# A change to a kernel

A Trainium2 kernel in raw Bass. Each change is traced through the code before it is run; then its result is given, and at the end why.

## The inputs

From the reference program:

~~~python
kernel_name = 'mk_gnn_preln_d4_gnn_r64_a2ced2'
~~~

The reference program's inputs, by name, type and shape:

~~~text
x: float32 [100000, 64]
src: int32 [50000]
dst: int32 [50000]
edge_attr_32: float32 [50000, 32]
edge_type_8: int32 [50000]
edge_weight1: float32 [50000, 1]
L0_gnn_W: float32 [64, 64]
L0_gnn_b: float32 [64]
L1_gnn_weight: float32 [8, 64, 64]
L2_gnn_q1_w: float32 [64, 64]
L2_gnn_q1_b: float32 [64]
L2_gnn_k1_w: float32 [64, 64]
L2_gnn_k1_b: float32 [64]
L2_gnn_v1_w: float32 [64, 64]
L2_gnn_v1_b: float32 [64]
L2_gnn_e1_w: float32 [32, 64]
L2_gnn_s1_w: float32 [64, 64]
L2_gnn_s1_b: float32 [64]
L2_gnn_q2_w: float32 [64, 64]
L2_gnn_q2_b: float32 [64]
L2_gnn_k2_w: float32 [64, 64]
L2_gnn_k2_b: float32 [64]
L2_gnn_v2_w: float32 [64, 64]
L2_gnn_v2_b: float32 [64]
L2_gnn_e2_w: float32 [32, 64]
L2_gnn_s2_w: float32 [64, 64]
L2_gnn_s2_b: float32 [64]
L2_gnn_skip_w: float32 [128, 64]
L2_gnn_skip_b: float32 [64]
L3_gnn_W1: float32 [64, 32]
L3_gnn_b1: float32 [32]
L3_gnn_W2: float32 [32, 64]
L3_gnn_b2: float32 [64]
~~~

## The kernel

This version passes the check below. Parts that the changes do not touch are left out, as marked.

~~~python
import numpy as np
import concourse.bass as bass
from concourse import mybir
from contextlib import ExitStack
fp32 = mybir.dt.float32
i32 = mybir.dt.int32
bf16 = mybir.dt.bfloat16
fp16 = mybir.dt.float16
ALU = mybir.AluOpType
ACT = mybir.ActivationFunctionType
AXX = mybir.AxisListType.X
P = 128
D = 64
# ... lines 14 to 19 stand in the diff
CHUNK = P * J
STEPS = 49
NP = STEPS * CHUNK
LAST = N - (STEPS - 1) * CHUNK
LAST_FULL, LAST_REST = LAST // P, LAST % P
B = 8
T = STEPS * B
TILES = NP // P
SPARE = 2 * B
PITCH = TILES + SPARE
SLOTS = 4
DEEP = 6
COLS = STEPS * J
HUGE = 3.0e38
S = 16
STAIRS = 74 * S
SLOT = 128
BLOCKS = STAIRS // S
QUARTERS = 4
WIDE = QUARTERS * P
RUNS = T // QUARTERS
# ... lines 41 to 45 left out
        self.number, self.slot, self.nth = number, slot, nth
def pipeline(eng, *stages, slots=2, oldest_first=False, order=None):
    if order is None:
        order = [(d, stage) for d, stage in enumerate(stages) if stage is not None]
# ... lines 50 to 57 left out
    end = STEPS // slots * slots
# ... lines 59 to 66 left out
def written_out(*stages, slots=2, order=None):
    if order is None:
        order = list(enumerate(stages))
    for c in range(STEPS + max(d for d, _ in order)):
        for d, stage in order:
            if 0 <= c - d < STEPS:
                stage(Batch(c - d, (c - d) % slots, (c - d) // slots + 1))
def columns(table, b):
    return table[:, b.number * B:(b.number + 1) * B]
def nothing(b):
    pass
class Link:
    def __init__(self, eng, sem):
        self.eng, self.sem, self.n = eng, sem, 0
    def __call__(self, ins):
        self.n += 1
        ins.then_inc(self.sem, 1)
        self.eng.wait_ge(self.sem, self.n)
# ... lines 85 to 91 stand in the diff
        self.g = g
        self.nc, self.name, self.stack, self.sems = nc, name, ExitStack(), []
    def __enter__(self):
        return self
# ... lines 96 to 99 left out
                def _(sp):
                    for sem in self.sems:
                        sp.sem_clear(sem)
        return self.stack.__exit__(*e)
    def sb(self, name, shape, dt=fp32):
        return self.stack.enter_context(self.nc.sbuf_tensor(f"{self.name}_{name}", shape, dt))
    def ps(self, name, shape, dt=fp32):
        return self.stack.enter_context(self.nc.psum_tensor(f"{self.name}_{name}", shape, dt))
    def sem(self, name):
        if (self.name, name) in DMA_SIGNALS or name.rstrip("0123456789") in DMA_SIGNALS:
            return self.g.keeper.enter_context(self.nc.semaphore(f"{self.name}_{name}"))
        self.sems.append(self.stack.enter_context(self.nc.semaphore(f"{self.name}_{name}")))
        return self.sems[-1]
def held(eng, sem, value, passed):
    eng.wait_ge(sem, value)
    eng.sem_inc(passed, 1)
def once_past(eng, sem, b, back):
    if not (isinstance(b.number, int) and b.number < back):
        eng.wait_ge(sem, b.number - (back - 1))
def spread(ap, width):
    return ap.unsqueeze(2).to_broadcast([ap.shape[0], ap.shape[1], width])
def each_group(row, groups):
    return row.unsqueeze(1).to_broadcast([row.shape[0], groups, row.shape[1]])
def grouped(ap, width):
    return ap.rearrange("p (g f) -> p g f", f=width)
# ... lines 125 to 127 left out
def build(nc, a, out):
    with ExitStack() as ctx:
# ... lines 130 to 137 left out
        g.passed = ctx.enter_context(nc.semaphore("passed"))
# ... lines 139 to 151 left out
        g.ident = keep("ident", [P, P])
# ... lines 153 to 163 left out
        with ExitStack() as early:
            def brief(name, shape, dt=fp32):
                return early.enter_context(nc.sbuf_tensor(name, shape, dt))
            g.zeros = brief("zeros", [P, 1024])
            g.dummy_row = brief("dummy_row", [P, 1])
            g.dst_rows = brief("dst_rows", [P, T], i32)
            g.dis = brief("dis", [P, COLS])
            g.dst_wide = brief("dst_wide", [P, WIDE])
            g.goes_on = brief("goes_on", [P, WIDE])
            g.first_first = brief("first_first", [P, P])
            g.first_last = brief("first_last", [P, P])
            g.last_first = brief("last_first", [P, P])
            g.last_last = brief("last_last", [P, P])
            for name in PAIR_WEIGHTS:
                setw(g, name, brief("w_" + name, [P, P]))
# ... lines 179 to 196 stand in the diff
                            [("s2", "bs2", g.g2), ("skip_a", "bskip", g.skip)], g.g2, g.h2)
            skip_dense(nc, g)
        with Room(nc, g, "gcn") as r:
            acc = r.sb("acc", [P, PITCH * MID])
# ... lines 201 to 213 left out
        self.edge = {}
def setw(g, name, ap):
    g.w[name] = ap
def setedge(g, name, ap):
    g.edge[name] = ap
def wide_load(eng, tile, flat, sem, shift=0):
    eng.dma_start(tile[0:RUNS - 1, :], flat[shift:shift + (RUNS - 1) * WIDE].rearrange("(r w) -> r w", w=WIDE)).then_inc(sem, 16)
    eng.dma_start(tile[RUNS - 1:RUNS, 0:E - (RUNS - 1) * WIDE - shift], flat[shift + (RUNS - 1) * WIDE:E].unsqueeze(0)).then_inc(sem, 16)
def by_quarter(tile):
    return tile.rearrange("p (r q) -> p q r", q=QUARTERS)
def setup(nc, g, a):
# ... lines 225 to 233 stand in the diff
        step_no = r.sb("step_no", [P, STAIRS])
        past = [r.sb(f"past{q}", [P, STAIRS]) for q in range(QUARTERS)]
        ones_row, path = r.sb("ones_row", [1, STAIRS]), r.sb("path", [1, STAIRS])
        at, edge, before = (r.sb(n, [P, S]) for n in ("at", "edge", "before"))
        node = r.sb("node", [P, S])
        one_i = r.sb("one_i", [P, 1], i32)
        need, ended, moved = (r.sb(n, [P, 1]) for n in ("need", "ended", "moved"))
        path_hbm = nc.dram_tensor("path_hbm", (BLOCKS, S), fp32, kind="Internal").ap()
        ps_steep, ps_path = r.ps("ps_steep", [P, 3 * 512]), r.ps("ps_path", [P, 3 * 512])
        ps_row = [r.ps(f"ps_row{k}", [P, WIDE]) for k in range(2)]
        cleared, loaded, weights, attrs, numbered, link_s, row_made, passed, turned, taken, stepped, path_made, path_put, path_in, ends_made, ends_turned = (
# ... lines 245 to 251 stand in the diff
                nc.gpsimd.iota(step_no[:, :], pattern=[[1, STAIRS]], base=0, channel_multiplier=0,
                               allow_small_or_imprecise_dtypes=True).then_inc(numbered, 1)
                nc.gpsimd.iota(tile_no[:, :], pattern=[[1, QUARTERS]], base=0, channel_multiplier=QUARTERS,
                               allow_small_or_imprecise_dtypes=True).then_inc(numbered, 1)
                nc.gpsimd.iota(at[:, :], pattern=[[1, S]], base=0, channel_multiplier=S,
                               allow_small_or_imprecise_dtypes=True).then_inc(numbered, 1)
                nc.gpsimd.iota(g.across[:, :], pattern=[[1, P]], base=0, channel_multiplier=0,
                               allow_small_or_imprecise_dtypes=True).then_inc(numbered, 1)
                nc.gpsimd.iota(g.dummy_row[:, :], pattern=[[0, 1]], base=TILES, channel_multiplier=PITCH,
                               allow_small_or_imprecise_dtypes=True).then_inc(numbered, 1)
                pool.wait_ge(cleared, 1)
                nc.gpsimd.affine_select(out=g.ident[:, :], in_=g.zeros[:, 0:P], compare_op=ALU.not_equal, fill=1.0,
                                        base=0, pattern=[[-1, P]], channel_multiplier=1).then_inc(numbered, 1)
            @block.sync
            def _(sp):
                sp.wait_ge(cleared, 1)
                wide_load(sp, dst_i, a["dst"], loaded)
# ... lines 269 to 275 stand in the diff
                sp.dma_start(g.attr[E:P * T, :].rearrange("(p k) d -> p (k d)", p=16),
                             g.zeros[0:16, 0:(P * T - E) * DE // 16]).then_inc(attrs, 16)
                for tab in (*g.acc0, g.t0, g.x1, g.x2, g.g1, g.h1, g.g2, g.h2, g.t3, g.t4):
                    width = tab.shape[1]
                    sp.dma_start(tab.rearrange("(p t) d -> p (t d)", t=PITCH)[:, TILES * width:PITCH * width],
                                 g.zeros[:, 0:SPARE * width]).then_inc(attrs, 16)
                sp.wait_ge(path_made, 1)
                sp.dma_start(path_hbm.rearrange("m s -> (m s)").unsqueeze(0), path[:, :]).then_inc(path_put, 16)
                sp.wait_ge(path_put, 16)
                sp.dma_start(edge[0:BLOCKS, :], path_hbm).then_inc(path_in, 16)
# ... lines 286 to 299 stand in the diff
                for t in w:
                    v.memset(w[t][:, :], 0.0)
                v.memset(g.eps[:, :], EPS)
# ... lines 303 to 309 stand in the diff
                link(v.tensor_scalar(jump[:, :], jump[:, :], float(P), None, ALU.add))
                link(v.tensor_scalar(last_i[:, :], dst_i[:, :].rearrange("r (q e) -> r q e", e=P)[:, :, P - 1], 7, None, ALU.logical_shift_right))
                link(v.tensor_copy(last[:, :], last_i[:, :]))
                dve.wait_ge(numbered, 6)
                link(v.tensor_tensor(last[:, :], last[:, :], tile_no[:, :], ALU.add))
                link(v.tensor_scalar(tile_no[:, :], tile_no[:, :], float(T - 1), float(STAIRS), ALU.is_ge, ALU.mult))
                link(v.tensor_tensor(last[:, :], last[:, :], tile_no[:, :], ALU.add))
                for q in range(QUARTERS):
                    v.tensor_scalar(past[q][:, :], step_no[:, :], last[:, q:q + 1], None, ALU.is_gt).then_inc(passed, 1)
                for given, row in ((src_i, src_row), (dst_i, dst_row)):
                    link(v.tensor_scalar(some_i[:, :], given[:, :], P - 1, None, ALU.bitwise_and))
                    link(v.tensor_copy(row[:, :], some_i[:, :]))
                    link(v.tensor_scalar(some_i[:, :], given[:, :], 7, None, ALU.logical_shift_right))
# ... lines 323 to 329 stand in the diff
                link(v.memset(g.goes_on[:, 0:1], 0.0))
                link(v.tensor_copy(g.goes_on[:, 1:WIDE], follow[:, 0:WIDE - 1]))
                dve.wait_ge(stepped, 1)
                v.tensor_copy(path[:, :], ps_path[0:1, 0:STAIRS]).then_inc(path_made, 1)
                v.scalar_tensor_tensor(g.steep[:, :], step_no[:, :], -float(P), ps_steep[:, 0:STAIRS], ALU.mult, ALU.add)
                for n, (_, to) in enumerate(turns):
                    dve.wait_ge(turned, n + 1)
# ... lines 337 to 344 left out
                v.tensor_scalar(diag[:, 1, :], g.ident[:, :], g.dst_wide[:, WIDE - 1:WIDE], None, ALU.mult).then_inc(ends_made, 1)
# ... lines 346 to 352 left out
                dve.wait_ge(path_in, 32)
# ... lines 354 to 371 left out
            def _(pe):
# ... lines 373 to 384 left out
                for n, (of, _) in enumerate(turns):
# ... lines 386 to 389 left out
                    done.then_inc(turned, 1)
# ... lines 391 to 395 left out
            def _(act):
                act.wait_ge(cleared, 1)
                count = 0
                def load(dst, src):
                    act.dma_start(dst, src).then_inc(weights, 16)
                for name, given in PAIR_WEIGHTS.items():
                    rows = a[given]
                    rows = rows[D:2 * D, :] if name == "skip_b" else rows[0:D, :]
                    for k in range(2):
                        load(w[name][k * D:(k + 1) * D, k * D:(k + 1) * D], rows)
                        count += 1
                for name, given in (("e1", "L2_gnn_e1_w"), ("e2", "L2_gnn_e2_w"), ("gcn2", "L3_gnn_W2")):
                    for k in range(4):
                        load(w[name][k * DE:(k + 1) * DE, k * D:(k + 1) * D], a[given])
# ... lines 410 to 417 stand in the diff
                    load(w[name][:, 0:f], a[given].unsqueeze(0).to_broadcast([P, f]))
                    count += 1
                act.wait_ge(weights, 16 * count)
class Counter:
    HALVES = ((0, 512), (512, COLS))
    def __init__(self, nc, r):
        self.nc = nc
        self.as_int, self.part_i = r.sb("as_int", [P, T], i32), r.sb("part_i", [P, T], i32)
        self.part_f, self.col_f = (r.sb(n, [P, T]) for n in ("part", "col"))
        self.iota = r.sb("iota", [P, COLS], fp16)
# ... lines 428 to 431 left out
        self.columns, self.blanked, self.hot, self.used, self.counted, self.root, self.rooted = (r.sem(n) for n in (
            "columns", "blanked", "hot", "used", "counted", "root", "rooted"))
    def number_columns(self):
        self.nc.gpsimd.iota(self.iota[:, :], pattern=[[1, COLS]], base=0, channel_multiplier=0,
                            allow_small_or_imprecise_dtypes=True).then_inc(self.columns, 1)
    def split(self, dve, link, index):
# ... lines 438 to 445 left out
        nc.vector.sem_inc(self.used, 2)
    def one_hot(self, dve, b):
        dve.wait_ge(self.used, b.number + 1)
        for t in range(B):
            at = bass.ds(b.number * B + t, 1)
            self.nc.vector.tensor_scalar(self.hot_part[:, b.slot, t, :], self.iota[:, 0:P], self.part_f[:, at], None, ALU.is_equal)
            last = self.nc.vector.tensor_scalar(self.hot_col[:, b.slot, t, :], self.iota[:, :], self.col_f[:, at], None, ALU.is_equal)
        last.then_inc(self.hot, 1)
    def begin(self, pe):
        pe.wait_ge(self.blanked, 1)
        for lo, hi in self.HALVES:
            self.nc.tensor.matmul(self.counts[:, lo:hi], self.blank[:, 0:P], self.blank[:, 0:hi - lo], start=True, stop=False,
                                  skip_group_check=True)
    def count(self, pe, b):
        pe.wait_ge(self.hot, b.number + 1)
        for t in range(B):
            for lo, hi in self.HALVES:
                last = self.nc.tensor.matmul(self.counts[:, lo:hi], self.hot_part[:, b.slot, t, :],
                                             self.hot_col[:, b.slot, t, lo:hi], start=False, stop=False, skip_group_check=True)
        last.then_inc(self.used, 1)
    def end(self, pe):
        for lo, hi in self.HALVES:
            last = self.nc.tensor.matmul(self.counts[:, lo:hi], self.blank[:, 0:P], self.blank[:, 0:hi - lo], start=False, stop=True,
                                         skip_group_check=True)
        last.then_inc(self.counted, 1)
    def invert(self, dve, link, to):
# ... lines 472 to 474 left out
        self.nc.vector.sem_inc(self.root, 1)
    def take_root(self, act, to):
        act.wait_ge(self.root, 1)
        self.nc.scalar.activation(to[:, :], to[:, :], ACT.Sqrt).then_inc(self.rooted, 1)
# ... lines 479 to 482 left out
        link_s = r.sem("link")
        with nc.Block() as block:
            @block.gpsimd
            def _(pool):
                counter.number_columns()
            @block.vector
            def _(dve):
                link = Link(dve, link_s)
                counter.split(dve, link, g.edge["src"])
                pipeline(dve, lambda b: counter.one_hot(dve, b))
                counter.invert(dve, link, g.dis)
            @block.tensor
            def _(pe):
                counter.begin(pe)
                pipeline(pe, lambda b: counter.count(pe, b))
                counter.end(pe)
            @block.scalar
            def _(act):
                counter.take_root(act, g.dis)
def transpose_pairs(nc, to, src, ident, n):
    for k in range(n):
        last = nc.tensor.transpose(to[:, k * P:(k + 1) * P], src[:, k * P:(k + 1) * P], ident[:, :])
    return last
def times(nc, to, left, weight, n, start=True, stop=True):
    wide = weight.shape[1]
    for k in range(n):
        last = nc.tensor.matmul(to[:, k * wide:(k + 1) * wide], left[:, k * P:(k + 1) * P], weight[:, :],
                                start=start, stop=stop, skip_group_check=not (start and stop))
# ... lines 511 to 515 left out
def diffusion_dense(nc, g, a):
    W = J * D
    with Room(nc, g, "dd") as r:
        x, cen, lo, hi = ([r.sb(f"{n}{k}", [P, W]) for k in range(DEEP)] for n in ("x", "cen", "t0", "base"))
        sq, hT, h0, rl = ([r.sb(f"{n}{k}", [P, W]) for k in range(2)] for n in ("sq", "hT", "h0", "rl"))
        sums, sd = r.sb("sums", [P, DEEP, J]), r.sb("sd", [P, DEEP, J])
        psT = [r.ps(f"psT{k}", [P, W]) for k in range(2)]
        psH = [r.ps(f"psH{k}", [P, W]) for k in range(2)]
        x_in = [r.sem(f"x_in{k}") for k in range(DEEP)]
        stored = [r.sem(f"stored{k}") for k in range(DEEP)]
        last_in = r.sem("last_in")
        grow = r.sb("grow", [P, COLS])
        x_free, o_free, link_s, squared, centred, summed, rooted, normed, turned, evac, product, h_made, mixed, relued, scaled, ready, cleared, lo_made, blended = (r.sem(n) for n in (
            "x_free", "o_free", "link", "squared", "centred", "summed", "rooted", "normed", "turned", "evac", "product", "h_made", "mixed", "relued", "scaled", "ready", "cleared", "lo_made", "blended"))
# ... lines 530 to 564 left out
                def close(b):
                    s = b.slot
                    dve.wait_ge(product, b.number + 1)
                    dve.wait_ge(scaled, b.number + 1)
                    dve.wait_ge(o_free, b.number + 1)
                    nc.vector.tensor_tensor(grouped(h0[s % 2][:, :], D), grouped(psH[s % 2][:, :], D), each_group(g.w["b0"][:, :], J), ALU.add).then_inc(h_made, 1)
                    dve.wait_ge(h_made, b.number + 1)
                    nc.vector.scalar_tensor_tensor(hi[s][:, :], h0[s % 2][:, :], 0.95, x[s][:, :], ALU.mult, ALU.add).then_inc(blended, 1)
# ... lines 573 to 587 left out
                def turn(b):
                    s = b.slot
                    act.wait_ge(turned, b.number + 1)
                    nc.scalar.activation(hT[s % 2][:, :], psT[s % 2][:, :], ACT.Relu).then_inc(evac, 1)
# ... lines 592 to 607 left out
            def _(pe):
                def turn(b):
                    s = b.slot
                    pe.wait_ge(normed, b.number + 1)
                    transpose_pairs(nc, psT[s % 2], cen[s], g.ident, J // 2).then_inc(turned, 1)
                    pe.wait_ge(evac, b.number + 1)
                    once_past(pe, h_made, b, 2)
                    times(nc, psH[s % 2], hT[s % 2], g.w["w0"], J // 2).then_inc(product, 1)
                pipeline(pe, order=[(0, turn), (2, nothing)], slots=DEEP)
# ... lines 617 to 633 left out
def gather(nc, buf, table, rows, sem, groups=B):
# ... lines 635 to 638 left out
def diffusion_edges(nc, g):
    W = B * D
    with Room(nc, g, "de") as r:
        rows = [r.sb(f"rows{k}", [P, W]) for k in range(2)]
        summed = [r.sb(f"summed{k}", [P, W]) for k in range(2)]
# ... lines 644 to 650 left out
        got = [r.sem(f"got{k}") for k in range(2)]
        added = [r.sem(f"added{k}") for k in range(2)]
        free, link_s, mask, dve_diag, src_rows, same_made, product, ready = (r.sem(n) for n in (
            "free", "link", "mask", "dve_diag", "src_rows", "same_made", "product", "ready"))
# ... lines 655 to 718 left out
                def turn(b):
                    pe.wait_ge(dve_diag, b.number + 1)
                    for h in range(2):
                        last = nc.tensor.matmul(ps_src[:, h * 512:(h + 1) * 512], g.ones[:, :],
                                                diag[:, :, :].rearrange("p b q -> p (b q)")[:, h * 512:(h + 1) * 512], start=True, stop=True)
                    last.then_inc(src_rows, 1)
# ... lines 725 to 738 left out
            def _(act):
                counter.take_root(act, g.dinv)
def diffusion_close(nc, g):
    W = J * D
    with Room(nc, g, "dc") as r:
        base, acc = ([r.sb(f"{n}{k}", [P, W]) for k in range(SLOTS)] for n in ("base", "acc"))
        tiny = r.sb("tiny", [P, COLS])
        x_in, stored = ([r.sem(f"{n}{k}") for k in range(SLOTS)] for n in ("x_in", "stored"))
        free, link_s, ready = (r.sem(n) for n in ("free", "link", "ready"))
        with nc.Block() as block:
            @block.sync
            def _(sp):
                sp.sem_inc(free, SLOTS)
                def load(b):
                    sp.wait_ge(free, b.number + 1)
                    sp.dma_start(base[b.slot][:, :], chunk_of(g.acc0[1], b.number)).then_inc(x_in[b.slot], 16)
                    sp.dma_start(acc[b.slot][:, :], chunk_of(g.acc0[0], b.number)).then_inc(x_in[b.slot], 16)
                pipeline(sp, load, slots=SLOTS)
            @block.vector
            def _(dve):
                link = Link(dve, link_s)
                link(nc.vector.tensor_scalar(tiny[:, :], g.dis[:, :], 0.05, None, ALU.mult))
                def close(b):
                    s = b.slot
                    link.restart()
                    dve.wait_ge(x_in[s], 32 * b.nth)
                    link(nc.vector.tensor_tensor(base[s][:, :], base[s][:, :], acc[s][:, :], ALU.add))
                    nc.vector.tensor_tensor(grouped(base[s][:, :], D), grouped(base[s][:, :], D), spread(tiny[:, bass.ds(b.number * J, J)], D), ALU.mult).then_inc(ready, 1)
                pipeline(dve, close, slots=SLOTS)
            @block.scalar
            def _(act):
                def store(b):
                    s = b.slot
                    act.wait_ge(ready, b.number + 1)
                    act.dma_start(chunk_of(g.x1, b.number), base[s][:, :]).then_inc(stored[s], 16)
                def landed(b):
                    act.wait_ge(stored[b.slot], 16 * b.nth)
                    act.sem_inc(free, 1)
                pipeline(act, store, None, landed, slots=SLOTS, oldest_first=True)
def merge_rows(nc, g, name, msgs, base, to, alpha=None):
    W = B * D
    with Room(nc, g, name) as r:
# ... lines 781 to 783 left out
        ps = [r.ps(f"ps{k}", [P, S * SLOT]) for k in range(2)]
        base_in = [r.sem(f"base_in{k}") for k in range(3)]
        stored = r.sem("stored")
        blanked, scaled, hot_made, summed, opened, added = (r.sem(n) for n in ("blanked", "scaled", "hot_made", "summed", "opened", "added"))
        def ready_by(m):
            return min(STEPS, 2 * m + 2)
        with nc.Block() as block:
# ... lines 791 to 802 left out
            def _(act):
                out = to.rearrange("(p t) d -> p (t d)", t=PITCH)
                for m in range(BLOCKS):
# ... lines 806 to 809 left out
                    if m >= 1:
                        act.wait_ge(stored, 16 * m)
                    act.dma_start(out[:, bass.ds(at, S * D)], win[m % 3][:, 0:S * D]).then_inc(stored, 16)
                act.wait_ge(stored, 16 * BLOCKS)
            @block.tensor
            def _(pe):
                pe.wait_ge(blanked, 1)
                for m in range(BLOCKS):
# ... lines 818 to 833 left out
                    done.then_inc(summed, 1)
            @block.vector
            def _(dve):
                v = nc.vector
                v.memset(blank[:, :], 0.0).then_inc(blanked, 1)
                made = 0
                for m in range(BLOCKS + 1):
                    if m < BLOCKS:
                        if alpha is not None:
                            for b in range(made, ready_by(m)):
                                part = grouped(msgs[:, b * W:(b + 1) * W], D)
                                v.tensor_tensor(part, part, spread(alpha[:, b * B:(b + 1) * B], D), ALU.mult).then_inc(scaled, 1)
                            made = ready_by(m)
                        if m >= 2:
                            dve.wait_ge(summed, m - 1)
                        v.tensor_tensor(hot[m % 2][:, :, :], each_group(g.across[:, :], S), spread(g.steep[:, m * S:(m + 1) * S], P),
                                        ALU.is_equal).then_inc(hot_made, 1)
                    if m >= 1:
                        n = m - 1
                        here = win[n % 3]
                        dve.wait_ge(base_in[n % 3], 16 * (n // 3 + 1))
                        if n >= 1:
                            reg = nc.vector.alloc_register(f"{name}_moved{n}")
                            nc.vector.load(reg, g.blocks[n:n + 1, 5:6])
                            at = dve.snap(reg, donate=True, min_val=0, max_val=S * D)
                            dve.wait_ge(added, n)
                            v.tensor_copy(here[:, 0:D], win[(n - 1) % 3][:, bass.ds(at, D)]).then_inc(opened, 1)
                            dve.wait_ge(opened, n)
# ... lines 862 to 963 stand in the diff
        values = r.sb("values", [P, T * D])
        attention_scores(nc, g, name, nodes, normalise, weights, biases, dense, scores, values)
        segment_softmax(nc, g, name, scores)
        merge_rows(nc, g, name + "w", values, base, to, scores)
def attention_scores(nc, g, name, nodes, normalise, weights, biases, dense, scores, values):
    W = B * D
    C = J * D
    wq, wk, wv, we = (g.w[n] for n in weights)
    bq, bk, bv = (g.w[n] for n in biases)
    pieces = [(h, n) for n in range(len(dense)) for h in range(2)]
    M = len(pieces)
    with Room(nc, g, name + "s") as r:
# ... lines 976 to 981 left out
        if normalise:
            sq = [r.sb(f"sq{k}", [P, C]) for k in range(2)]
            sums, sd = r.sb("sums", [P, 2, J]), [r.sb(f"sd{k}", [P, 2, J]) for k in range(2)]
        psS, psD, psE, psQ, psK, psV, psX, psY = (r.ps(n, [P, 512]) for n in ("psS", "psD", "psE", "psQ", "psK", "psV", "psX", "psY"))
        got, ea_in, stored = ([r.sem(f"{n}{k}") for k in range(SLOTS)] for n in ("got", "ea_in", "stored"))
# ... lines 987 to 990 left out
        with nc.Block() as block:
            @block.gpsimd
            def _(pool):
                def fetch(b):
                    s = b.slot
                    if not (isinstance(b.number, int) and b.number < SLOTS):
                        held(pool, turned_h, b.number - (SLOTS - 1), g.passed)
                    gather(nc, ends[s][:, 0:W], nodes, columns(g.src_rows, b), got[s])
                    gather(nc, ends[s][:, W:C], nodes, columns(g.dst_rows, b), got[s])
                written_out(fetch, slots=SLOTS)
            @block.sync
            def _(sp):
                rows = g.attr.rearrange("(c t p) d -> c p t d", p=P, t=B)
                sp.sem_inc(o_free, 2)
                def load(b):
                    once_past(sp, turned_h, b, 2)
                    sp.dma_start(grouped(ea[b.slot % 2][:, :], DE), rows[b.number]).then_inc(ea_in[b.slot], 16)
                    sp.dma_start(xd[b.slot % 2][:, :], chunk_of(nodes, b.number)).then_inc(ea_in[b.slot], 16)
                def store(b):
                    sp.wait_ge(piece_read, b.number * M + M)
                    for n, (_, _, to) in enumerate(dense):
                        sp.dma_start(chunk_of(to, b.number), outs[n][b.slot % 2][:, :]).then_inc(stored[b.slot], 16)
                def landed(b):
                    sp.wait_ge(stored[b.slot], 16 * len(dense) * b.nth)
                    sp.sem_inc(o_free, 1)
                pipeline(sp, order=[(0, load), (3, store), (4, landed)], slots=SLOTS)
            def inputs_ready(eng, b):
                eng.wait_ge(got[b.slot], 16 * 2 * B * b.nth)
                eng.wait_ge(ea_in[b.slot], 32 * b.nth)
# ... lines 1020 to 1137 left out
        fence, fence_back, keep_back, last = (r.sb(n, [P, WIDE]) for n in ("fence", "fence_back", "keep_back", "last"))
# ... lines 1139 to 1143 left out
        tail = r.sb("tail", [P, 1])
        two = r.sb("two", [P, 1])
        ps = r.ps("ps", [P, 2 * P])
# ... lines 1147 to 1149 left out
        packed_s, turned, done_s, turned_back = (r.sem(n) for n in ("packed", "turned", "done", "turned_back"))
        link_s, spread_s, rows_s, shifted, exped = (r.sem(n) for n in ("link", "diag", "rows", "shifted", "exped"))
# ... lines 1152 to 1167 left out
            def _(act):
                act.wait_ge(shifted, 1)
                nc.scalar.activation(scores[:, :], scores[:, :], ACT.Exp, scale=0.125).then_inc(exped, 1)
# ... lines 1171 to 1219 left out
def skip_dense(nc, g):
    W = J * D
    with Room(nc, g, "sk") as r:
        x, g2, sk = ([r.sb(f"{n}{k}", [P, W]) for k in range(DEEP)] for n in ("x", "g2", "sk"))
        g2T, cen, hT, sq = ([r.sb(f"{n}{k}", [P, W]) for k in range(2)] for n in ("g2T", "cen", "hT", "sq"))
        o = [r.sb(f"o{k}", [P, J * MID]) for k in range(DEEP)]
        sums, sd = r.sb("sums", [P, DEEP, J]), r.sb("sd", [P, DEEP, J])
        psA, psB, psT = (r.ps(n, [P, W]) for n in ("psA", "psB", "psT"))
        psO = [r.ps(f"psO{k}", [P, J * MID]) for k in range(2)]
        x_in, stored, o_stored = ([r.sem(f"{n}{k}") for k in range(DEEP)] for n in ("x_in", "stored", "o_stored"))
# ... lines 1230 to 1235 left out
            def _(sp):
                sp.sem_inc(free, DEEP)
                def load(b):
                    sp.wait_ge(free, b.number + 1)
                    sp.dma_start(g2[b.slot][:, :], chunk_of(g.h2, b.number)).then_inc(x_in[b.slot], 16)
                    sp.dma_start(sk[b.slot][:, :], chunk_of(g.skip, b.number)).then_inc(x_in[b.slot], 16)
                    sp.dma_start(x[b.slot][:, :], chunk_of(g.x2, b.number)).then_inc(x_in[b.slot], 16)
                pipeline(sp, load, slots=DEEP)
# ... lines 1244 to 1328 left out
def gcn_edges(nc, g, name, nodes, acc, middle):
    W = B * MID
    with Room(nc, g, name) as r:
        msgs = r.sb("msgs", [P, T * MID])
        hot = [r.sb(f"hot{k}", [P, S, P]) for k in range(2)]
        blank = r.sb("blank", [P, 512], bf16)
        ps = [r.ps(f"ps{k}", [P, S * SLOT]) for k in range(2)]
        got = [r.sem(f"got{k}") for k in range(4)]
        acc_in = r.sem("acc_in")
        arrived, blanked, hot_made, summed, added, link_s, done_made = (r.sem(n) for n in (
            "arrived", "blanked", "hot_made", "summed", "added", "link", "done_made"))
        done = [r.sb(f"done{k}", [P, S * MID]) for k in range(3)]
        done_out = r.sem("done_out")
        with nc.Block() as block:
            @block.gpsimd
            def _(pool):
                for b in range(STEPS):
                    if b >= 4:
                        held(pool, arrived, b - 3, g.passed)
                    gather(nc, msgs[:, b * W:(b + 1) * W], nodes, g.src_rows[:, b * B:(b + 1) * B], got[b % 4])
            @block.sync
            def _(sp):
                for k in range(4):
                    part = slice(k * (PITCH // 4) * MID, (k + 1) * (PITCH // 4) * MID)
                    sp.dma_start(acc[:, part], nodes.rearrange("(p t) d -> p (t d)", t=PITCH)[:, part]).then_inc(acc_in, 16)
                for b in range(STEPS):
                    sp.wait_ge(got[b % 4], 16 * B * (b // 4 + 1))
                    sp.sem_inc(arrived, 1)
# ... lines 1357 to 1430 left out
def gcn_close(nc, g, agg, out):
    W = J * D
    M = J * MID
# ... lines 1434 to 1436 left out
        psT = [r.ps(f"psT{k}", [P, M]) for k in range(2)]
        psH = [r.ps(f"psH{k}", [P, W]) for k in range(2)]
        x_in, stored = ([r.sem(f"{n}{k}") for k in range(DEEP)] for n in ("x_in", "stored"))
        last_out = r.sem("last_out")
        free, biased, scaled, turned, evac, product, ready = (r.sem(n) for n in (
            "free", "biased", "scaled", "turned", "evac", "product", "ready"))
        with nc.Block() as block:
            @block.sync
            def _(sp):
                sp.sem_inc(free, DEEP)
                def load(b):
                    sp.wait_ge(free, b.number + 1)
                    sp.dma_start(x[b.slot][:, :], chunk_of(g.x3, b.number)).then_inc(x_in[b.slot], 16)
                pipeline(sp, load, slots=DEEP)
# ... lines 1451 to 1457 left out
                def close(b):
                    s = b.slot
                    dve.wait_ge(product, b.number + 1)
                    dve.wait_ge(biased, b.number + 1)
                    nc.vector.tensor_tensor(x[s][:, :], x[s][:, :], psH[s % 2][:, :], ALU.add).then_inc(ready, 1)
                pipeline(dve, scale, close, slots=DEEP)
            @block.tensor
            def _(pe):
                def turn(b):
                    s = b.slot
                    pe.wait_ge(scaled, b.number + 1)
                    transpose_pairs(nc, psT[s % 2], u[s % 2], g.ident, J // 4).then_inc(turned, 1)
                    pe.wait_ge(evac, b.number + 1)
                    once_past(pe, ready, b, 2)
                    times(nc, psH[s % 2], uT[s % 2], g.w["gcn2"], J // 4).then_inc(product, 1)
                pipeline(pe, order=[(0, turn), (2, nothing)], slots=DEEP)
            @block.scalar
            def _(act):
                def turn(b):
                    act.wait_ge(turned, b.number + 1)
                    nc.scalar.activation(uT[b.slot % 2][:, :], psT[b.slot % 2][:, :], ACT.Copy).then_inc(evac, 1)
# ... lines 1479 to 1493 left out
            def _(pool):
                def bias(b):
                    s = b.slot
                    held(pool, x_in[s], 16 * b.nth, g.passed)
                    nc.gpsimd.tensor_tensor(grouped(x[s][:, :], D), grouped(x[s][:, :], D), each_group(g.w["bg2"][:, :], J), ALU.add).then_inc(biased, 1)
                pipeline(pool, bias, slots=DEEP)
# ... lines 1500 to 1504 left out
def kernel(**inputs):
# ... lines 1506 to 1511 left out
    for name in NAMES + ["W0T"]:
# ... lines 1513 to 1515 left out
        given[name] = nc.dram_tensor(f"in_{name}", v.shape, _mybir.dt.from_np(v.dtype), kind="ExternalInput").ap()
# ... lines 1517 to 1520 left out
~~~

## The check

Each version is built for the chip and then run in the instruction-level simulator with its race detector on. The run must end, and the outputs must be finite and agree with the reference within bounds. A version can fail by a data race, a semaphore race, a deadlock, NaN or inf, wrong values, a read of memory that it has not written, or a refusal by the build. The simulator fills memory that was never written with NaN and refuses most reads of bytes that still belong to an earlier tile.

## Change 1, to the kernel above

~~~diff
--- before.py
+++ after.py
@@ -14,6 +14,7 @@
 DE = 32
 MID = 32
 RELS = 8
+PAIRS = RELS // 2
 N = 100000
 E = 50000
 J = 16
@@ -85,7 +86,7 @@
     def restart(self):
         self.eng.sem_clear(self.sem)
         self.n = 0
-DMA_SIGNALS = {"loaded", "weights", "attrs", "zeroed", "o_stored", "x_in", "stored", "got", "ea_in", "seam_got", "seam_put", "last_in", "last_out", "path_put", "path_in", "acc_in", "done_out", "base_in",
+DMA_SIGNALS = {"loaded", "weights", "attrs", "zeroed", "o_stored", "x_in", "stored", "got", "ea_in", "seam_got", "seam_put", "last_in", "last_out", "path_put", "path_in", "acc_in", "done_out", "base_in", "types_in",
                ("de", "added0"), ("de", "added1"), ("dd", "cleared")}
 class Room:
     def __init__(self, nc, g, name):
@@ -179,18 +180,18 @@
             for name in ("e1", "e2"):
                 setw(g, name, brief("w_" + name, [P, 4 * D]))
             setw(g, "gcn1", brief("w_gcn1", [P, 2 * MID]))
-            setw(g, "rel", brief("w_rel", [P, RELS * D]))
+            setw(g, "rel", brief("w_rel", [P, PAIRS * D]))
             for name in EARLY_BIASES:
                 setw(g, name, brief("b_" + name, [P, D]))
             with ExitStack() as first:
-                for name in ("src", "dst", "src_row", "etype", "norm"):
+                for name in ("src", "dst", "src_row", "norm"):
                     setedge(g, name, first.enter_context(nc.sbuf_tensor("edge_" + name, [P, T], fp32)))
                 setup(nc, g, a)
                 out_degrees(nc, g)
                 diffusion_dense(nc, g, a)
                 diffusion_edges(nc, g)
                 diffusion_close(nc, g)
-                relation_edges(nc, g)
+                relation_edges(nc, g, a)
             attention_edges(nc, g, "at1", g.x2, True, ("q1", "k1", "v1", "e1"), ("bq1", "bk1", "bv1"),
                             [("s1", "bs1", g.g1)], g.g1, g.h1)
             attention_edges(nc, g, "at2", g.h1, False, ("q2", "k2", "v2", "e2"), ("bq2", "bk2", "bv2"),
@@ -225,9 +226,9 @@
     w = g.w
     PARTS = ((0, 512), (512, 1024), (1024, STAIRS))
     with Room(nc, g, "setup") as r:
-        src_i, dst_i, next_i, later_i, type_i, some_i = (r.sb(n, [P, WIDE], i32) for n in ("src_i", "dst_i", "next_i", "later_i", "type_i", "some_i"))
-        src, norm, etype, jump, src_row, dst_row, high, follow = (r.sb(n, [P, WIDE]) for n in (
-            "src", "norm", "etype", "jump", "src_row", "dst_row", "high", "follow"))
+        src_i, dst_i, next_i, later_i, some_i = (r.sb(n, [P, WIDE], i32) for n in ("src_i", "dst_i", "next_i", "later_i", "some_i"))
+        src, norm, jump, src_row, dst_row, high, follow = (r.sb(n, [P, WIDE]) for n in (
+            "src", "norm", "jump", "src_row", "dst_row", "high", "follow"))
         diag = r.sb("diag", [P, 2, P])
         tile_no, last = r.sb("tile_no", [P, QUARTERS]), r.sb("last", [P, QUARTERS])
         last_i = r.sb("last_i", [P, QUARTERS], i32)
@@ -245,7 +246,7 @@
             r.sem(n) for n in ("cleared", "loaded", "weights", "attrs", "numbered", "link", "row_made", "passed", "turned", "taken", "stepped",
                                "path_made", "path_put", "path_in", "ends_made", "ends_turned"))
         turns = ((src_row, g.edge["src_row"]), (dst_row, None), (src, g.edge["src"]), (g.dst_wide, g.edge["dst"]),
-                 (etype, g.edge["etype"]), (norm, g.edge["norm"]))
+                 (norm, g.edge["norm"]))
         with nc.Block() as block:
             @block.gpsimd
             def _(pool):
@@ -269,7 +270,6 @@
                 wide_load(sp, later_i, a["dst"], loaded, shift=P)
                 wide_load(sp, next_i, a["dst"], loaded, shift=1)
                 wide_load(sp, src_i, a["src"], loaded)
-                wide_load(sp, type_i, a["edge_type_8"], loaded)
                 wide_load(sp, norm, a["edge_weight1"].rearrange("e o -> (e o)"), loaded)
                 sp.dma_start(g.attr[0:E, :].rearrange("(p k) d -> p (k d)", p=80),
                              a["edge_attr_32"].rearrange("(p k) d -> p (k d)", p=80)).then_inc(attrs, 16)
@@ -286,14 +286,13 @@
                 sp.dma_start(before[1:BLOCKS, :], path_hbm[0:BLOCKS - 1, :]).then_inc(path_in, 16)
                 sp.wait_ge(path_in, 32)
                 sp.wait_ge(attrs, 32 + 11 * 16)
-                sp.wait_ge(loaded, 12 * 16)
+                sp.wait_ge(loaded, 10 * 16)
             @block.vector
             def _(dve):
                 link = Link(dve, link_s)
                 v = nc.vector
                 for t in (src_i, dst_i, next_i, later_i):
                     v.memset(t[:, :], NP - 1)
-                v.memset(type_i[:, :], 0)
                 v.memset(norm[:, :], 0.0)
                 v.memset(g.ones[:, :], 1.0)
                 v.memset(g.zeros[:, :], 0.0)
@@ -303,7 +302,7 @@
                 v.memset(ones_row[:, :], 1.0)
                 v.memset(edge[:, :], 0.0)
                 v.memset(before[:, :], 0.0).then_inc(cleared, 1)
-                dve.wait_ge(loaded, 12 * 16)
+                dve.wait_ge(loaded, 10 * 16)
                 link(v.tensor_copy(g.dst_wide[:, :], dst_i[:, :]))
                 link(v.tensor_copy(jump[:, :], later_i[:, :]))
                 link(v.tensor_tensor(jump[:, :], jump[:, :], g.dst_wide[:, :], ALU.subtract))
@@ -323,7 +322,6 @@
                     link(v.tensor_copy(high[:, :], some_i[:, :]))
                     link(v.scalar_tensor_tensor(row[:, :], row[:, :], float(PITCH), high[:, :], ALU.mult, ALU.add))
                 link(v.tensor_copy(src[:, :], src_i[:, :]))
-                link(v.tensor_copy(etype[:, :], type_i[:, :]))
                 v.sem_inc(row_made, 1)
                 link(v.tensor_copy(follow[:, :], next_i[:, :]))
                 link(v.tensor_tensor(follow[:, :], g.dst_wide[:, :], follow[:, :], ALU.is_equal))
@@ -410,8 +408,8 @@
                         count += 1
                 for k in range(2):
                     load(w["gcn1"][k * D:(k + 1) * D, k * MID:(k + 1) * MID], a["L3_gnn_W1"])
-                    load(w["rel"][k * D:(k + 1) * D, :].rearrange("i (r o) -> i r o", r=RELS),
-                         a["L1_gnn_weight"].rearrange("r i o -> i r o"))
+                    load(w["rel"][k * D:(k + 1) * D, :].rearrange("i (q o) -> i q o", q=PAIRS),
+                         a["L1_gnn_weight"].rearrange("(q k) i o -> k i q o", k=2)[k])
                     count += 2
                 for name, given in BIASES.items():
                     f = a[given].shape[0]
@@ -862,102 +860,139 @@
                         dve.wait_ge(summed, n + 1)
                         v.tensor_tensor(grouped(here[:, 0:S * D], D), grouped(here[:, 0:S * D], D),
                                         grouped(ps[n % 2][:, :], SLOT)[:, :, 0:D], ALU.add).then_inc(added, 1)
-def relation_edges(nc, g):
+def relation_edges(nc, g, a):
     W = B * D
     with Room(nc, g, "rem") as outer:
         msgs = outer.sb("msgs", [P, T * D])
-        relation_messages(nc, g, msgs)
+        relation_messages(nc, g, a, msgs)
         merge_rows(nc, g, "rew", msgs, g.x1, g.x2)
-def relation_messages(nc, g, msgs):
+def relation_messages(nc, g, a, msgs):
     W = B * D
+    C = B * P
     with Room(nc, g, "re") as r:
-        rows, hT, cen = ([r.sb(f"{n}{k}", [P, W]) for k in range(2)] for n in ("rows", "hT", "cen"))
-        sq = r.sb("sq", [P, W])
-        sums, sd = r.sb("sums", [P, B]), [r.sb(f"sd{k}", [P, B]) for k in range(2)]
-        rel = r.sb("rel", [P, RELS])
-        coef = r.sb("coef", [P, B, RELS])
-        picked = [r.sb(f"picked{k}", [P, RELS * D]) for k in range(2)]
-        psT = r.ps("psT", [P, W])
-        psR = [r.ps(f"psR{k}", [P, RELS * D]) for k in range(4)]
-        got = [r.sem(f"got{k}") for k in range(2)]
-        free, link_s, relno, centred, squared, summed, rooted, turned, evac, product, read, reduced = (r.sem(n) for n in (
-            "free", "link", "relno", "centred", "squared", "summed", "rooted", "turned", "evac", "product", "read", "reduced"))
+        rows, cen, sq = ([r.sb(f"{n}{k}", [P, W]) for k in range(2)] for n in ("rows", "cen", "sq"))
+        hT = [r.sb(f"hT{k}", [P, C]) for k in range(2)]
+        types_i = [r.sb(f"types_i{k}", [P, C], i32) for k in range(2)]
+        types = [r.sb(f"types{k}", [P, C]) for k in range(2)]
+        own = [r.sb(f"own{q}", [P, C]) for q in range(PAIRS)]
+        sums, sd = r.sb("sums", [P, B]), [r.sb(f"sd{k}", [P, B]) for k in range(4)]
+        pair, relation = r.sb("pair", [P, PAIRS]), r.sb("relation", [P, PAIRS])
+        psT = [r.ps(f"psT{k}", [P, C]) for k in range(2)]
+        psR = [r.ps(f"psR{k}", [P, C]) for k in range(2)]
+        got, types_in = ([r.sem(f"{n}{k}") for k in range(2)] for n in ("got", "types_in"))
+        masked, used = ([r.sem(f"{n}{q}") for q in range(PAIRS)] for n in ("masked", "used"))
+        free, link_s, numbered, centred, squared, summed, rooted, turned, evac, typed, product, made = (r.sem(n) for n in (
+            "free", "link", "numbered", "centred", "squared", "summed", "rooted", "turned", "evac", "typed", "product", "made"))
+        tail = E - (STEPS - 1) * C
         with nc.Block() as block:
             @block.gpsimd
             def _(pool):
-                nc.gpsimd.iota(rel[:, :], pattern=[[1, RELS]], base=0, channel_multiplier=0,
-                               allow_small_or_imprecise_dtypes=True).then_inc(relno, 1)
+                nc.gpsimd.iota(pair[:, :], pattern=[[2, PAIRS]], base=0, channel_multiplier=0,
+                               allow_small_or_imprecise_dtypes=True).then_inc(numbered, 1)
                 pool.sem_inc(free, 2)
                 def fetch(b):
                     s = b.slot
                     held(pool, free, b.number + 1, g.passed)
                     gather(nc, rows[s], g.x1, columns(g.src_rows, b), got[s])
                 written_out(fetch)
+            @block.sync
+            def _(sp):
+                def load(b):
+                    if b.number >= 2:
+                        sp.wait_ge(typed, b.number - 1)
+                    n = C if b.number < STEPS - 1 else tail
+                    sp.dma_start(types_i[b.slot][:, 0:n],
+                                 a["edge_type_8"][b.number * C:b.number * C + n].unsqueeze(0).to_broadcast([P, n])).then_inc(types_in[b.slot], 16)
+                written_out(load)
             @block.vector
             def _(dve):
                 link = Link(dve, link_s)
-                dve.wait_ge(relno, 1)
+                dve.wait_ge(numbered, 1)
+                link(nc.vector.tensor_copy(relation[0:D, :], pair[0:D, :]))
+                link(nc.vector.tensor_scalar(relation[D:P, :], pair[D:P, :], 1.0, None, ALU.add))
                 def centre(b):
-                    s = b.slot
-                    dve.wait_ge(got[s], 16 * B * b.nth)
-                    once_past(dve, turned, b, 2)
+                    s = b.slot % 2
+                    dve.wait_ge(got[s], 16 * B * (b.number // 2 + 1))
+                    if b.number >= 2:
+                        dve.wait_ge(turned, b.number - 1)
+                        dve.wait_ge(squared, b.number - 1)
                     mean_off(nc, link, rows[s][:, :], cen[s][:, :], sums[:, :], B).then_inc(centred, 1)
                     dve.wait_ge(centred, b.number + 1)
                     nc.vector.sem_inc(free, 1)
                 def variance(b):
                     dve.wait_ge(squared, b.number + 1)
-                    nc.vector.tensor_reduce(sd[b.slot][:, :], grouped(sq[:, :], D), AXX, ALU.add).then_inc(summed, 1)
-                def pick(b):
-                    s = b.slot
-                    at = bass.ds(b.number * B, B)
-                    link(nc.vector.tensor_tensor(coef[:, :, :], each_group(rel[:, :], B), spread(g.edge["etype"][:, at], RELS), ALU.is_equal))
+                    nc.vector.tensor_reduce(sd[b.slot][:, :], grouped(sq[b.slot % 2][:, :], D), AXX, ALU.add).then_inc(summed, 1)
+                def mask(b):
+                    s = b.slot % 2
+                    dve.wait_ge(evac, b.number + 1)
+                    dve.wait_ge(typed, b.number + 1)
+                    for q in range(PAIRS):
+                        if b.number >= 1:
+                            dve.wait_ge(used[q], b.number)
+                        nc.vector.scalar_tensor_tensor(own[q][:, :], types[s][:, :], relation[:, q:q + 1], hT[s][:, :],
+                                                       ALU.is_equal, ALU.mult).then_inc(masked[q], 1)
+                def close(b):
+                    s = b.slot
+                    at = slice(b.number * B, (b.number + 1) * B)
                     dve.wait_ge(rooted, b.number + 1)
                     link(nc.vector.reciprocal(sd[s][:, :], sd[s][:, :]))
                     link(nc.vector.tensor_tensor(sd[s][:, :], sd[s][:, :], g.edge["norm"][:, at], ALU.mult))
-                    link(nc.vector.tensor_tensor(coef[:, :, :], coef[:, :, :], spread(sd[s][:, :], RELS), ALU.mult))
-                    def own(t):
-                        dve.wait_ge(product, b.number * B + t + 1)
-                        if t >= 2:
-                            dve.wait_ge(reduced, b.number * B + (t - 1))
-                        nc.vector.tensor_tensor(grouped(picked[t % 2][:, :], D), grouped(psR[t % 4][:, :], D),
-                                                spread(coef[:, t, :], D), ALU.mult).then_inc(read, 1)
-                    link.restart()
-                    own(0)
-                    for t in range(B):
-                        if t + 1 < B:
-                            own(t + 1)
-                        dve.wait_ge(read, b.number * B + t + 1)
-                        nc.vector.tensor_reduce(msgs[:, bass.ds(b.number * W + t * D, D)], picked[t % 2][:, :].rearrange("p (r o) -> p o r", r=RELS), AXX, ALU.add).then_inc(reduced, 1)
-                    dve.wait_ge(reduced, b.number * B + B)
-                pipeline(dve, order=[(1, variance), (2, pick), (0, centre), (4, nothing)])
+                    dve.wait_ge(product, b.number + 1)
+                    nc.vector.tensor_tensor(grouped(msgs[:, b.number * W:(b.number + 1) * W], D), grouped(psR[s % 2][:, :], P)[:, :, 0:D],
+                                            spread(sd[s][:, :], D), ALU.mult).then_inc(made, 1)
+                written_out(order=[(0, centre), (3, close), (1, variance), (1, mask)], slots=4)
+                dve.wait_ge(made, STEPS)
             @block.scalar
             def _(act):
                 def square(b):
                     act.wait_ge(centred, b.number + 1)
-                    once_past(act, summed, b, 1)
-                    nc.scalar.activation(sq[:, :], cen[b.slot][:, :], ACT.Square).then_inc(squared, 1)
+                    if b.number >= 2:
+                        act.wait_ge(summed, b.number - 1)
+                    nc.scalar.activation(sq[b.slot % 2][:, :], cen[b.slot % 2][:, :], ACT.Square).then_inc(squared, 1)
+                def turn(b):
+                    s = b.slot % 2
+                    act.wait_ge(turned, b.number + 1)
+                    if b.number >= 2:
+                        act.wait_ge(masked[PAIRS - 1], b.number - 1)
+                    nc.scalar.activation(hT[s][:, :], psT[s][:, :], ACT.Relu).then_inc(evac, 1)
+                def convert(b):
+                    s = b.slot % 2
+                    act.wait_ge(types_in[s], 16 * (b.number // 2 + 1))
+                    if b.number >= 2:
+                        act.wait_ge(masked[PAIRS - 1], b.number - 1)
+                    nc.scalar.activation(types[s][:, :], types_i[s][:, :], ACT.Copy).then_inc(typed, 1)
                 def root(b):
                     act.wait_ge(summed, b.number + 1)
                     nc.scalar.activation(sd[b.slot][:, :], sd[b.slot][:, :], ACT.Sqrt, bias=g.eps[:, :], scale=1.0 / D).then_inc(rooted, 1)
-                def turn(b):
-                    act.wait_ge(turned, b.number + 1)
-                    nc.scalar.activation(hT[b.slot][:, :], psT[:, :], ACT.Relu).then_inc(evac, 1)
-                pipeline(act, order=[(1, root), (1, turn), (0, square)])
+                written_out(order=[(0, convert), (0, square), (0, turn), (1, root)], slots=4)
             @block.tensor
             def _(pe):
                 def turn(b):
+                    s = b.slot % 2
                     pe.wait_ge(centred, b.number + 1)
-                    transpose_pairs(nc, psT, cen[b.slot], g.ident, B // 2).then_inc(turned, 1)
+                    if b.number >= 2:
+                        pe.wait_ge(evac, b.number - 1)
+                    for t in range(B):
+                        last = nc.tensor.matmul(psT[s][:, t * P:(t + 1) * P], each_group(cen[s][:, t * D:(t + 1) * D], 2), g.ident[:, :],
+                                                start=True, stop=True)
+                    last.then_inc(turned, 1)
                 def relate(b):
-                    s = b.slot
-                    pe.wait_ge(evac, b.number + 1)
-                    for t in range(B):
-                        if not (isinstance(b.number, int) and b.number == 0 and t < 4):
-                            pe.wait_ge(read, b.number * B + (t - 3))
-                        h = (t % 2) * D
-                        nc.tensor.matmul(psR[t % 4][:, :], hT[s][h:h + D, (t // 2) * P:(t // 2 + 1) * P],
-                                         g.w["rel"][h:h + D, :], start=True, stop=True).then_inc(product, 1)
-                pipeline(pe, order=[(2, relate), (1, turn), (4, nothing)])
+                    s = b.slot % 2
+                    if b.number >= 2:
+                        pe.wait_ge(made, b.number - 1)
+                    for q in range(PAIRS):
+                        pe.wait_ge(masked[q], b.number + 1)
+                        for t in range(B):
+                            last = nc.tensor.matmul(psR[s][:, t * P:(t + 1) * P], own[q][:, t * P:(t + 1) * P],
+                                                    each_group(g.w["rel"][:, q * D:(q + 1) * D], 2),
+                                                    start=(q == 0), stop=(q == PAIRS - 1), skip_group_check=True)
+                        if q == PAIRS - 1:
+                            last.then_inc(product, 1)
+                        else:
+                            last.then_inc(used[q], 1)
+                    pe.wait_ge(product, b.number + 1)
+                    pe.sem_inc(used[PAIRS - 1], 1)
+                written_out(order=[(0, turn), (1, relate)], slots=4)
 def attention_edges(nc, g, name, nodes, normalise, weights, biases, dense, base, to):
     with Room(nc, g, name) as r:
         scores = r.sb("scores", [P, T])
~~~

### Trace

1. Hunks in the diff's order.
- `PAIRS = 4` is added, and `"types_in"` joins `DMA_SIGNALS`.
- `rel` weights shrink from [P, 512] to [P, 256]. The edge table `etype` goes. `relation_edges` now takes `a`.
- Setup drops `type_i`, `etype`, one turn, one `wide_load`, one memset and one copy. The `loaded` waits go from 12\*16 to 10\*16.
- The `rel` load becomes pairs: rows k\*64.. hold relations 2q+k.
- `relation_messages` is rewritten. New buffers are `types_i`, `types`, `own`, `pair`, `relation` and wide `hT`. PSUM holds `psT` 2x[P,1024] and `psR` 2x[P,1024]. New semaphores are `types_in`, `masked`, `used`, `numbered`, `typed` and `made`.

2. Setup counts. Does 10\*16 match? `wide_load` issues two DMAs of 16. Five loads remain (dst, later, next, src, norm), which gives 10 DMAs and 160. Both waiters were changed. `for n, (_, to) in enumerate(turns)` and its PE twin iterate the shortened tuple, so `turned` still counts to its length. Closed.

3. Weights. `"(q k) i o -> k i q o"` indexed by `[k]` gives [i, q, o] = [64, 4, 64], which fills 256 columns of 64 rows. There is still one DMA per k, and `count += 2` still covers gcn1 and rel. All 128 rows are written for k=0,1. `relation[0:D]` is 2q and `relation[D:P]` is `pair`+1 = 2q+1, matching the rows. Both writes are linked before the first mask.

4. Types. Who writes `types_i`? SP loads C=1024 columns per batch. The last, b=48, uses `tail` = 50000-48\*1024 = 848. Are columns 848..1023 unwritten? Slot 0 was filled in full by b=0 through b=46, so they hold old finite types. The norm was memset to 0.0 past E, so such messages are scaled by zero. The reload of slot b%2 waits `typed >= b-1`, meaning the convert of b-2 has finished. One DMA is in flight per semaphore, and `16 * (b.number // 2 + 1)` is its full count. No race here.

5. Slots under `written_out(..., slots=4)`. Pool fetches with two slots, and DVE uses `b.slot % 2`, which agrees because 4 is even. `got[s]` waits 128\*(b//2+1). `free` starts at 2 and gains one after each `centred` wait, so `rows` is reused in order. `sd[b%4]` is rewritten by variance(b) in trip b+1, while close(b-4) ran in trip b-1, and close waited on `rooted`. Does that close overlap the rewrite? Close(b-4)'s last reader of `sd` signals `made`. Relate(b-2) waits `made >= b-3`, and the `used` it raises gates mask(b-1), which waits `used[q] >= b-1` and precedes variance(b). Ordered.

6. Other buffers. `cen` for b waits `turned >= b-1` and `squared >= b-1`, covering both readers of b-2. `sq` waits `summed >= b-1`. `psT` waits `evac >= b-1`. `hT` and `types` wait `masked[3] >= b-1`; that is the last mask, and masks 0..2 precede it on DVE's strict FIFO. `own[q]` waits `used[q] >= b`; for q=3 this is raised by `pe.sem_inc(used[PAIRS - 1], 1)` after `pe.wait_ge(product, b.number + 1)`, a completed matmul. `psR[s]` waits `made >= b-1`. All reuse is ordered.

7. Can the engines block each other? Take trip c=5. DVE runs centre(5), close(2), variance(4), mask(4). Close(2) needs relate(2), which ran in PE trip 3 and needed `made >= 1`, from close(0) in DVE trip 3. Mask(4) needs `used >= 4`, from relate(3) in PE trip 4, which needs `made >= 2`, from close(1) in DVE trip 4. Act turn(5) needs `masked[3] >= 4`, from mask(3) in DVE trip 4, and PE turn(5), which needs centre(5) and `evac >= 4`. Every edge points to an earlier item. At c=0 only stage 0 items run; at c=51 only close(48) is left. No cycle.

8. Operands. PSUM: 2\*4 KiB + 2\*4 KiB = 16 KiB, exactly eight banks. Each matmul output is 128 fp32 columns starting at a multiple of 512 bytes, inside one bank. `each_group(cen[...], 2)` repeats 64 columns to 128 stationary columns with dim 0 as the partitions, so the product with identity puts the same 64 features on both partition halves, as `relation` needs. The moving `each_group(g.w["rel"][...], 2)` has 128 columns and the output has 128. Masks read SBUF only, and close has one PSUM input. SBUF growth is about 34 KiB in a room near 154 KiB with `msgs`, and the remaining printed tables are small.

9. Accumulation in `psR`. `start=(q == 0), stop=(q == PAIRS - 1), skip_group_check=True`, with q outer and t inner. Columns t\*128 put t=0..3 in the first bank and t=4..7 in the second. What does the start flag of t=1 do to t=0? On the Trainium skill's PSUM page, a matmul that starts a group clears the written bits over the whole 2 KiB bank in the quadrants written, not only over its own columns, and a later matmul without the flag overwrites wherever the bit is clear.

By hand for bank 0, q=0:
- t=0 starts, writes columns 0..127 and sets their bits.
- t=1 starts, clears all the bank's bits and sets 128..255.
- t=2 and t=3 do likewise.
- At the end only columns 384..511 have their bits set. The data of t=0..2 is present, but its bits are clear.

At q=1, start=False: t=0 finds clear bits and overwrites, so the q=0 product is lost. t=1 and t=2 do the same. t=3 finds set bits and adds. For q=2 and q=3 all bits are set and all tiles add. Bank 1 repeats this with t=4,5,6 losing and t=7 right.

10. Could something rescue q=0? Each edge has one type, so its message comes from exactly one q, and `own[q]` is zero for the others. For an edge of type 0 or 1 in t=0,1,2,4,5,6, q=1 overwrites its message with zero and later pairs add zero. Nothing blanks the bank first: in `relate` no 512-wide start matmul precedes the loop, unlike `Counter.begin`, which opens a whole half before matmuls with start=False. The group check is switched off. The schedule is fixed by PE program order, so the loss recurs in all 49 batches.

11. Size of the effect: with types spread over eight relations, one quarter of the edges in six of eight tiles, about 19 percent, send zero instead of their relation message. `close` passes these zeros to `msgs`, and `merge_rows` adds them into `g.x2`, which feeds the first attention layer and `skip_dense`. The values stay finite. The left-out calls of `times` cannot be used to judge the bit rule either way.

12. Weighing. Semaphores, slots and setup counts closed. The certain fault is the start flag on four column groups of one bank while each is still to be accumulated. The forecast is finite outputs missing the messages of relations 0 and 1 for most tiles, hence wrong values. The remaining doubt is the width of the check's bounds.

Verdict before the run: it gives wrong values (chance of passing: 19 in 100).

### Result

The version was refused by the build.

~~~text
AssertionError: matmul: the stationary operand (lhsT) lowers to [[512, 128], [0, 2], [1, 64]], which must be a [K, M] pattern with exactly one free dimension (got 3 dims including the partition dim); slice or rearrange lhsT so its free dims merge (the compiler back end: "RHS AP can only have one free dimension")
  line 968, in relation_messages: @block.tensor
  line 995, in _: written_out(order=[(0, turn), (1, relate)], slots=4)
  line 74, in written_out: stage(Batch(c - d, (c - d) % slots, (c - d) // slots + 1))
  line 976, in turn: last = nc.tensor.matmul(psT[s][:, t * P:(t + 1) * P], each_group(cen[s][:, t * D:(t + 1) * D], 2), g.ident[:, :],
~~~

## Trying a fix

The message refuses `turn`'s stationary operand: `each_group(cen[s][:, t * D:(t + 1) * D], 2)` lowers to 128 partitions of step 512, then `[0, 2]` and `[1, 64]`, two free dimensions where one is allowed. Change 1 brought that line, and a step of 0 cannot merge with the 64 columns. The repair must still put the 64 features on partitions 0 to 63 and again on 64 to 127, as `relation` and `rel` need. Two matmuls per tile, each with plain `cen` columns and its own half of `psT`, supply this without a wider `cen`. In `relate`, `each_group` is the moving operand, outside the message. The accumulation fault of steps 9 and 10 lies behind the refusal: each bank of `psR` gets four clears at q=0, so only t=0 and t=4 may start.

~~~diff
--- before.py
+++ after.py
@@ -974,6 +974,7 @@
                         pe.wait_ge(evac, b.number - 1)
                     for t in range(B):
-                        last = nc.tensor.matmul(psT[s][:, t * P:(t + 1) * P], each_group(cen[s][:, t * D:(t + 1) * D], 2), g.ident[:, :],
-                                                start=True, stop=True)
+                        for h in range(2):
+                            last = nc.tensor.matmul(psT[s][h * D:(h + 1) * D, t * P:(t + 1) * P], cen[s][:, t * D:(t + 1) * D],
+                                                    g.ident[:, :], start=True, stop=True)
                     last.then_inc(turned, 1)
                 def relate(b):
@@ -986,5 +987,5 @@
                             last = nc.tensor.matmul(psR[s][:, t * P:(t + 1) * P], own[q][:, t * P:(t + 1) * P],
                                                     each_group(g.w["rel"][:, q * D:(q + 1) * D], 2),
-                                                    start=(q == 0), stop=(q == PAIRS - 1), skip_group_check=True)
+                                                    start=(q == 0 and t % 4 == 0), stop=(q == PAIRS - 1), skip_group_check=True)
                         if q == PAIRS - 1:
                             last.then_inc(product, 1)
~~~

Each stationary operand now has one free dimension of 64, and both halves of `psT` are written before `turned` rises on the last matmul. In `psR`, t=0 and t=4 clear a bank each; the other q=0 tiles overwrite on clear bits and later pairs add. Semaphore counts and memory totals stay. The risks are an output starting at partition 64, the repeated moving operand in `relate`, and left-out helpers; they look moderate. Chance of passing: 77 in 100.

The patched version passed the check.

The run confirms that the build takes both patched lines and that the outputs agree; it was not made on a chip. The patch cures the refusal and keeps both copies of the features. It adds one matmul per tile: `turn` now issues 16 per batch instead of 8. The `start` hunk was never run alone, so the loss it prevents is argued, not shown. The repeated moving operand in `relate` passed as it stood.

## Why change 1 failed

The rule comes from the build's message: a matmul's stationary operand must be a [K, M] pattern with exactly one free dimension. Before the change these lines kept it, because `turn` went through `transpose_pairs`, whose operands are plain 128-column slices, and `relate` took a plain slice of `hT`.

The second rule, for the start flag in `relate`, is the PSUM one that step 9 applies. The build stopped before any value was computed, so no run showed that loss.

On a chip. The build refuses this version, so no program exists and nothing reaches a chip.

The trace in hindsight. Step 8 went wrong. It tested the column count and the partition dimension of `each_group(cen[...], 2)`, then took a step-0 dimension in the stationary operand as legal. The printed body of `each_group` shows the two free dimensions. The stationary operands in the printed passing code, such as `left[:, k * P:(k + 1) * P]`, are plain slices or single indexed rows, so the operand's novelty was the printed sign.

The same step's "near 154 KiB" is loose. `msgs` is 98 KiB and the large buffers of the rewritten `relation_messages` 52 KiB, so the room is about 150 KiB; the patched version keeps these sizes.

Steps 9 and 10 hold by the zero-region rule. Step 12 forecast finite but wrong outputs without having ruled out a refusal, and the refusal came first.

To carry over. When a change feeds a broadcast or regrouped view to a matmul, lower the pattern for each operand separately: the stationary one must merge to a single free dimension, though the moving one here may keep a step-0 repeat.
